# A change to a kernel

A Trainium2 kernel in Tile. Each change is traced through the code before it is run; then its result is given, and at the end why.

## The inputs

From the reference program:

~~~python
kernel_name = 'mk_adj_preln_d2_adj_1024_c7a37e'
def setup_inputs(seed: int = 0):
    np.random.seed(seed)
    _w = jnp.asarray
    def _rec_inputs():
        import jax
        import jax.numpy as jnp
        _gk = jax.random.key(seed)
        x = 7.22e-05 + 1 * jax.random.normal(jax.random.fold_in(_gk, 1), (2708, 1024), jnp.float32)
        _w = (1.0 + jnp.arange(2708, dtype=jnp.float32)) ** -0.5
        _w = _w / _w.mean()
        _pij = jnp.clip(0.0118168 * _w[:, None] * _w[None, :], 0.0, 1.0)
        _a = jax.random.uniform(jax.random.fold_in(_gk, 2), (2708, 2708)) < _pij
        adj = _a.astype(jnp.int32)
        return x, adj
    x, adj = _rec_inputs()
    def _L0_gnn_setup():
        import jax, jax.numpy as jnp
        import numpy as np
        N, D, O = (8192, 1024, 1024)
        key = jax.random.key(seed)
        ks = jax.random.split(key, 6)
        s = 1.0 / np.sqrt(D)
        x = jax.random.normal(ks[0], (N, D), dtype=jnp.float32)
        adj = jax.random.randint(ks[1], (N, N), 0, 2, dtype=jnp.int32)
        Wf = jax.random.normal(ks[2], (D, D), dtype=jnp.float32) * s
        Wg = jax.random.normal(ks[3], (D, D), dtype=jnp.float32) * s
        W = jax.random.normal(ks[4], (D, O), dtype=jnp.float32) * s
        bf = jnp.zeros((D,), dtype=jnp.float32)
        bg = jnp.zeros((D,), dtype=jnp.float32)
        bW = jnp.zeros((O,), dtype=jnp.float32)
        return {'x': x, 'adj': adj, 'Wf': Wf, 'bf': bf, 'Wg': Wg, 'bg': bg, 'W': W, 'bW': bW}
    _L0_gnn_all = _L0_gnn_setup()
    _L0_gnn_in = {k: v for k, v in _L0_gnn_all.items() if k in ('Wf', 'bf', 'Wg', 'bg', 'W', 'bW', )}
    del _L0_gnn_all
    def _L1_gnn_setup():
        import jax, jax.numpy as jnp
        import numpy as np
        N = 8192
        F_IN = 1024
        F_OUT = 1024
        ALPHA = 0.2
        NEG_INF = -9000000000000000.0
        key = jax.random.key(seed)
        k0, k1, k2, k3, k4 = jax.random.split(key, 5)
        input = jax.random.normal(k0, (N, F_IN), dtype=jnp.float32)
        W = jax.random.normal(k1, (F_IN, F_OUT), dtype=jnp.float32) * np.sqrt(2.0 / (F_IN + F_OUT)).astype(np.float32)
        a1 = jax.random.normal(k2, (F_OUT, 1), dtype=jnp.float32) * 0.05
        a2 = jax.random.normal(k3, (F_OUT, 1), dtype=jnp.float32) * 0.05
        adj = jax.random.randint(k4, (N, N), 0, 2, dtype=jnp.int32)
        return {'input': input, 'adj': adj, 'W': W, 'a1': a1, 'a2': a2}
    _L1_gnn_all = _L1_gnn_setup()
    _L1_gnn_in = {k: v for k, v in _L1_gnn_all.items() if k in ('W', 'a1', 'a2', )}
    del _L1_gnn_all
    return {
        "x": x,
        "adj": adj,
        "L0_gnn_Wf": _L0_gnn_in["Wf"],
        "L0_gnn_bf": _L0_gnn_in["bf"],
        "L0_gnn_Wg": _L0_gnn_in["Wg"],
        "L0_gnn_bg": _L0_gnn_in["bg"],
        "L0_gnn_W": _L0_gnn_in["W"],
        "L0_gnn_bW": _L0_gnn_in["bW"],
        "L1_gnn_W": _L1_gnn_in["W"],
        "L1_gnn_a1": _L1_gnn_in["a1"],
        "L1_gnn_a2": _L1_gnn_in["a2"],
    }
~~~

## The kernel

This version passes the check below. Parts that the changes do not touch are left out, as marked.

~~~python
from contextlib import ExitStack
import concourse.bass as bass
import concourse.tile as tile
from concourse import mybir
from concourse.masks import make_identity
from concourse._compat import with_exitstack
FP = mybir.dt.float32
BF = mybir.dt.bfloat16
I32 = mybir.dt.int32
AF = mybir.ActivationFunctionType
OP = mybir.AluOpType
AX = mybir.AxisListType
BIG = 2.0 ** 100
EPS = 1e-5
ALPHA = 0.2
P = 128
W = 512
B32 = 32
M1, M5, M6, M7, M3, M2, M4 = range(7)
BY_SCORES = (M1, M6, M5, M2, M7, M3, M4)
class InOrder:
    class Engine:
        def __init__(self, owner, engine):
            self.owner, self.engine = owner, engine
        def __getattr__(self, name):
            f = getattr(self.engine, name)
            def issue(*a, **k):
                i = f(*a, **k)
                return self.owner.tc.keep_in_program_order(i) if self.owner.hold else i
            return issue
    def __init__(self, tc):
        self.tc, self.nc, self.hold = tc, tc.nc, False
        self.vector = self.Engine(self, tc.nc.vector)
    def __getattr__(self, name):
        return getattr(self.nc, name)
# ... lines 36 to 51 left out
):
    nc = InOrder(tc)
    N, D = x.shape
    NC = D // P
    NH = NC // 2
    NP = N // W
    NM = P // 2
    NY = N - NP * W - P
# ... lines 60 to 62 left out
    F = W // P
    MONO, TINY = F * NP, F * NP + 1
    NT = TINY + 1
# ... lines 66 to 74 left out
    NCOL = sum(len(q) for q in pieces)
    HALF = first_col[1] + F
    col_of = {t: first_col[p] + i for p in reversed(range(NP)) for i, (t, _) in enumerate(pieces[p])}
    pairs = [(t, t + 1) for t in range(0, MONO, 2)]
    NQ = len(pairs)
    pair_of = {t: (t // 2, t % 2) for t in range(MONO)}
    LEFT = NQ
    units = pairs + [(MONO, TINY)]
    order_of_units = [(q, k) for k in range(2) for q in range(NQ)] + [(LEFT, 0), (LEFT, 1)]
    WX, HX = width[0], width[0] // 2
    consts = ctx.enter_context(tc.tile_pool(name="consts", bufs=1))
    slots = ctx.enter_context(tc.tile_pool(name="slots", bufs=54))
    strm = ctx.enter_context(tc.tile_pool(name="strm", bufs=12))
    gts = ctx.enter_context(tc.tile_pool(name="gts", bufs=1))
    stats = ctx.enter_context(tc.tile_pool(name="stats", bufs=4))
    psum = ctx.enter_context(tc.tile_pool(name="psum", bufs=8, space=bass.MemoryType.PSUM))
    dram = ctx.enter_context(tc.tile_pool(name="dram", bufs=1, space=bass.MemoryType.DRAM))
    def slot(name, shape=(P, WX), dt=FP):
        return slots.tile(list(shape), dt, tag="slot", name=name)
    def stream(name, shape=(P, D), dt=FP):
        return strm.tile(list(shape), dt, tag="strm", name=name)
    def in_16(o, i):
        n = o.shape[0]
        k = n // 16 * 16
        return [(o, i)] if n in (k, 1) or not k or i.shape[0] != n else [(o[:k], i[:k]), (o[k:], i[k:])]
    def load(o, i):
        for a, b in in_16(o, i):
            tc.keep_in_program_order(nc.sync.dma_start(a, b))
    def store(o, i):
        for a, b in in_16(o, i):
            nc.gpsimd.dma_start(a, b)
    def bank(name, shape=(P, W), dt=FP):
        return psum.tile(list(shape), dt, tag="bank", name=name)
    def both(name):
        return [gts.tile([P, NH * WX], FP, tag=f"gt{e}", name=f"{name}{e}") for e in range(2)]
    hs_d = [dram.tile([P, 8, NH, P], FP, name=f"hs_d{q}") for q in range(NQ)]
    groups = [[q, q + 1] for q in range(0, NQ, 2)]
    group_of = {q: (i, j) for i, g in enumerate(groups) for j, q in enumerate(g)}
    assert sorted(group_of) == list(range(NQ))
    hg_d = [[dram.tile([P, 7, len(g), W], FP, name=f"hg{l}_d{i}") for i, g in enumerate(groups)] for l in range(2)]
    hsl_d = dram.tile([P, 2, NH, P], FP, name="hsl_d")
    hgl_d = [dram.tile([P, 2, W + P], FP, name=f"hgl{l}_d") for l in range(2)]
    md_d = dram.tile([P, 7, NH, W], FP, name="md_d")
    wt_d = [dram.tile([P, 4, NH, W], FP, name=f"wt{l}_d") for l in range(2)]
    mk_d = [dram.tile([P, NQ + 1, 2, width[p]], BF, name=f"mk_d{p}") for p in range(NP)]
    x1_d = [dram.tile([P if t < TINY else NY, D], FP, name=f"x1_d{t}") for t in range(NT)]
    ident = consts.tile([P, P], FP, name="ident")
    make_identity(nc, ident)
    eps = consts.tile([P, 1], FP, name="eps")
    nc.vector.memset(eps, EPS)
    ones = consts.tile([P, P], FP, name="ones")
    nc.vector.memset(ones, 1.0)
    tinyT = consts.tile([P, 2, NH, B32], FP, name="tinyT")
    carry = consts.tile([P, 2, NH, P], FP, name="carry")
    flip = [0]
    def copy(o, i):
        flip[0] ^= 1
        (nc.vector.tensor_copy if flip[0] else nc.scalar.copy)(o, i)
    later, credit = [], [0.0]
    def put(us, go, fetch=None, takes_psum=False, ready=None):
        later.append([us, fetch, go, takes_psum, ready])
    def one():
        for it in later[:2]:
            if it[1]:
                it[1]()
                it[1] = None
        us, _, go = later.pop(0)[:3]
        go()
        return us
    def behind(us, psum_free=False):
        credit[0] = min(credit[0] + us, 2 * us)
        while later and credit[0] > 0 and (psum_free or not later[0][3]) and (not later[0][4] or later[0][4]()):
            credit[0] -= one()
    def flush():
        while later:
            one()
    wab = [consts.tile([P, D], FP, name=f"wab{k}") for k in range(2)]
    def row_to_all(v, t):
        load(t, bass.AP(tensor=v.tensor, offset=v.offset, ap=[[0, P], [1, D]]))
        return t
    junk = consts.tile([P, W], BF, name="junk")
    def dot(o, a, b, more=0.0):
        n = o.shape[0]
        part = stats.tile([P, 2], FP, name="part")
        for e in range(2):
            nc.vector.scalar_tensor_tensor(junk[:n], a[e], 1.0, b[e], op0=OP.mult, op1=OP.mult, accum_out=part[:n, e:e + 1])
        nc.vector.scalar_tensor_tensor(o, part[:n, 0:1], more, part[:n, 1:2], op0=OP.add, op1=OP.add)
    def halves(t):
        return [t[:, e * W:(e + 1) * W] for e in range(2)]
    def row_halves(name, from_stream=False):
        return halves(stream(name)) if from_stream else [slot(name)[:, :W] for _ in range(2)]
    def spread(o, cols):
        at = 0
        for g in range(0, len(cols), 4):
            ps = bank("sp_ps")
            w = 0
            for cl in cols[g:g + 4]:
                n = cl.shape[0]
                nc.tensor.transpose(ps[:, w:w + n], cl.to_broadcast([n, P]), ident[:n, :n])
                w += n
            copy(o[:, at:at + w], ps[:, :w])
            at += w
    def add(o, a, b):
        nc.vector.tensor_tensor(o, a, b, OP.add)
    def sub(o, a, b):
        nc.vector.tensor_tensor(o, a, b, OP.subtract)
    def columns_of(p, col):
        return [col[:n, i:i + 1] for i, (_, n) in enumerate(pieces[p])]
    def load_rows_of(t, o, a):
        for e in range(2):
            if t == TINY:
                nc.gpsimd.memset(o[e], 0.0)
            for ps, r in places[t]:
                load(o[e][ps], a[r:r + ps.stop - ps.start, e * W:(e + 1) * W])
    def by_quarters(a, r, e):
        return [(slice(B32 * g, B32 * g + NY), a[r:r + NY, e * W + g * P:e * W + (g + 1) * P]) for g in range(P // B32)]
    of_rows = {}
    def moments(t):
        n = t[0].shape[0]
        st = stats.tile([P, 2, 6], FP, name="bn")
        for e in range(2):
            nc.vector.bn_stats(st[:n, e], t[e])
        mv = stats.tile([P, 2], FP, name="mv")
        nc.vector.bn_aggr(mv[:n], st[:n].rearrange("p a b -> p (a b)"))
        rs = stats.tile([P, 2], FP, name="rs")
        nc.scalar.activation(rs[:n, :1], mv[:n, 1:2], AF.Sqrt, bias=eps[:n])
        of_rows[id(t)] = mv, rs
    def normalize(t, into=None):
        n = t[0].shape[0]
        if id(t) not in of_rows:
            moments(t)
        mv, rs = of_rows.pop(id(t))
        nc.vector.reciprocal(rs[:n, :1], rs[:n, :1])
        nc.vector.tensor_scalar(rs[:n, 1:], mv[:n, :1], rs[:n, :1], -1.0, op0=OP.mult, op1=OP.mult)
        for e in range(2):
            nc.scalar.activation((into or t)[e], t[e], AF.Relu, bias=rs[:n, 1:], scale=rs[:n, :1])
    def left_h(l, hm, ht):
        for e in range(2):
            store(hgl_d[l][:, e, :W], hm[e])
            for d in range(NH):
                g = slice(B32 * d, B32 * (d + 1))
                store(hgl_d[l][g, e, W:], ht[e][g, d * P:(d + 1) * P])
    def pair_h(l, q, ha, hb):
        n = P
        on = nc.vector if l else nc.gpsimd
        g1, g2 = stream("g1", (P, 2, W)), stream("g2", (P, 2, W))
        s1, s2, s3, s4 = g1[:n, 0], g1[:n, 1], g2[:n, 0], g2[:n, 1]
        on.tensor_tensor(s1, ha[1], hb[1], OP.add)
        on.tensor_tensor(s2, s1, ha[0], OP.subtract)
        on.tensor_tensor(s3, ha[0], ha[1], OP.subtract)
        on.tensor_tensor(s4, hb[0], s2, OP.subtract)
        i, j = group_of[q]
        for m, h in ((M1, ha[0]), (M2, hb[0]), (M4, hb[1])):
            store(hg_d[l][i][:n, m, j], h)
        store(hg_d[l][i][:n, M5:M6 + 1, j], g1[:n])
        store(hg_d[l][i][:n, M7:M3 + 1, j], g2[:n])
    u = consts.tile([P, NC], FP, name="u")
    v = consts.tile([P, NC], FP, name="v")
    c0 = consts.tile([P, 1], FP, name="c0")
    r_ = consts.tile([P, NCOL], FP, name="r")
    vb = [None, None]
    made, turned_tiles = set(), set()
    def make_pairs():
        xs, hT = {}, {}
        def fetch(q):
            xs[q] = []
            for t in units[q]:
                xs[q].append(row_halves("x"))
                load_rows_of(t, xs[q][-1], x)
        def norms(q):
            for k in range(2):
                normalize(xs[q][k])
        def rows(q):
            left_h(0, *xs[q]) if q == LEFT else pair_h(0, q, *xs[q])
        def turned(q, k, e):
            t = units[q][k]
            ps = bank("h_ps", (P, NH, P))
            for c in range(NH):
                nc.tensor.transpose(ps[:, c, :], xs[q][k][e][:, c * P:(c + 1) * P], ident)
            for i, (s, n) in enumerate(pieces[0]):
                if s == t:
                    o = first_h[e].rearrange("p (c i) -> p c i", c=NH)[:, :, i * P:i * P + n]
                    nc.vector.tensor_copy(o, ps[:, :, :n])
            return ps
        def transposes(q):
            if q == LEFT:
                two = stream("hsl", (P, 2, NH, P))
                for e in range(2):
                    nc.scalar.copy(two[:, e], turned(q, 0, e))
                    nc.scalar.copy(tinyT[:, e], turned(q, 1, e)[:, :, :B32])
                store(hsl_d.rearrange("p e c j -> p (e c j)"), two.rearrange("p e c j -> p (e c j)"))
            else:
                ts = [stream("hsT", (P, 2, NH, P)) for _ in range(4)]
                hT[q] = ts, lambda i: ts[i // 2][:, i % 2]
                for k, e, i in ((0, 0, 0), (0, 1, 3), (1, 0, 7), (1, 1, 6)):
                    nc.scalar.copy(hT[q][1](i), turned(q, k, e))
            turned_tiles.update(units[q])
        def sums(q):
            if q == LEFT:
                return
            ts, i = hT.pop(q)
            at = {m: i(k) for k, m in enumerate(BY_SCORES)}
            add(at[M5], i(7), at[M4])
            sub(at[M6], at[M5], at[M1])
            sub(at[M7], at[M1], i(7))
            sub(at[M3], at[M2], at[M6])
            for g, t in enumerate(ts):
                store(hs_d[q][:, 2 * g:2 * g + 2].rearrange("p m c j -> p (m c j)"), t.rearrange("p m c j -> p (m c j)"))
        def dots(q):
            for k, t in enumerate(units[q]):
                c = col_of[t]
                dot(r_[:, c:c + 1], xs[q][k], [vb[e][:, :W] for e in range(2)], c0)
                if t == MONO:
                    nc.gpsimd.dma_start(r_[:NM, HALF:HALF + 1], r_[NM:, c:c + 1])
        def drop(q, what):
            seen.setdefault(q, set()).add(what)
            if len(seen[q]) == 2:
                xs.pop(q)
        def last(q):
            sums(q)
            drop(q, "sums")
            made.add(q)
        def bias(q):
            dots(q)
            drop(q, "dots")
        seen = {}
        put_norms = lambda q: put(4.2, lambda: norms(q), lambda: fetch(q))
        put_rows = lambda q: put(0.5, lambda: rows(q))
        put_dots = lambda q: put(3.2, lambda: bias(q), ready=lambda: vb[0] is not None)
        todo = [0, 1, LEFT] + list(range(2, NQ))
        put_norms(todo[0])
        for i, q in enumerate(todo):
            if i + 1 < len(todo):
                put_norms(todo[i + 1])
            put_rows(q)
            put(0.5, lambda q=q: transposes(q), takes_psum=True)
            if i > 1:
                put_dots(q)
            put(2.7 if q != LEFT else 0.0, lambda q=q: last(q))
            if i == 1:
                put_dots(todo[0])
                put_dots(todo[1])
    def make_until(q):
        while min(q, NQ - 1) not in made:
            one()
    def load_rows(w, c, name):
        t = stream(name)
        load(t, w[c * P:(c + 1) * P, :])
        return t
    wgT, wfT, M, m_left = [None, None], {}, {}, {}
    def fetch_wg(b):
        return [load_rows(wg, 4 * b + i, "wg") for i in range(4)]
    def transposed_wg(b, ws):
        wgT[b] = [slot(f"wgT{c}_{b}")[:, :W] for c in range(NC)]
        turn = lambda ps, c, i: nc.tensor.transpose(ps[:, i * P:(i + 1) * P], ws[i][:, c * P:(c + 1) * P], ident)
        if b == 0:
            ps = [bank("wT_ps") for _ in range(NC)]
            for i in range(4):
                for c in range(NC):
                    turn(ps[c], c, i)
            for c in range(NC):
                copy(wgT[b][c], ps[c])
            return
        for c in range(NC):
            ps = bank("wT_ps")
            for i in range(4):
                turn(ps, c, i)
            nc.scalar.copy(wgT[b][c], ps)
    def bias_of_g(i, ws):
        dot(u[:, i:i + 1], halves(ws[i % 4]), halves(bfb))
    def transposed_wf(a):
        wt = rows_of_wf.pop(a)
        wfT[a] = [slot(f"wfT{a}_{e}", (P, NH, P)) for e in range(2)]
        for e in range(2):
            ps = bank("wT_ps", (P, NH, P))
            for c in range(NH):
                nc.tensor.transpose(ps[:, c, :], wt[:, e * W + c * P:e * W + (c + 1) * P], ident)
            nc.scalar.copy(wfT[a][e], ps)
        dot(v[:, a:a + 1], halves(wt), halves(bgb))
    def side_of_q(m, k, s):
        m_left[m, k] = s
        store(md_d[:, m, k, :], s)
    def half_row_of_M(a, b):
        ps = bank("M_ps")
        for c in range(NC):
            nc.tensor.matmul(ps, wfT[a][c // NH][:, c % NH, :], wgT[b][c], start=(c == 0), stop=(c == NC - 1))
        M[a, b] = slot(f"M{a}_{b}")[:, :W]
        nc.scalar.copy(M[a, b], ps)
        if b == 0:
            side_of_q(M1 if a < NH else M2, a % NH, M[a, b])
    def left_of_q(k):
        a11, a12, a21, a22 = M.pop((k, 0)), M.pop((k + NH, 0)), M.pop((k, 1)), M.pop((k + NH, 1))
        s1, s2, s4 = (slot(f"ms{i}")[:, :W] for i in range(3))
        add(s1, a21, a22)
        side_of_q(M5, k, s1)
        sub(s2, s1, a11)
        side_of_q(M6, k, s2)
        sub(s4, a12, s2)
        side_of_q(M3, k, s4)
        sub(a21, a11, a21)
        side_of_q(M7, k, a21)
        side_of_q(M4, k, a22)
# ... lines 377 to 382 left out
    later[0][1]()
    later[0][1] = None
    bfb = row_to_all(bf, wab[0])
    transposed_wg(0, ws)
# ... lines 387 to 402 left out
    for k in range(NH):
        for a in (k, k + NH):
            half_row_of_M(a, 1)
            wfT.pop(a)
            behind(5.5, True)
        left_of_q(k)
    while not turned_tiles.issuperset(t for t, _ in pieces[0]):
        one()
    picks = []
    for name, gs in (("pick_lo", (0, 1)), ("pick_hi", (0, 2, 3))):
        t = consts.tile([P, P], FP, name=name)
# ... lines 414 to 419 left out
        picks.append(t)
    def accumulate(left, right, K, h, order, then, evict, name, prepare={}, rate=0.0, by_k=False, more={}):
        acc = {}
        at = {M1: "x", M2: "x", M5: "y", M3: "y", M6: "z", M7: "z", M4: "v" if by_k else "z"}
        for m in order:
            start = at[m] not in acc
            if start:
                acc[at[m]] = [bank(f"{name}{at[m]}{d}") for d in range(NH)]
            ps = [t[:, :h] for t in acc[at[m]]]
            for k, d in ([(k, d) for k in range(K) for d in range(NH)] if by_k else
                         [(k, d) for d in range(NH) for k in range(K)]):
                nc.tensor.matmul(ps[d], left(m, k, d), right(m, k), start=(start and k == 0),
                                 stop=(k == K - 1 and m not in more), skip_group_check=True)
                if by_k and d == NH - 1 and k % 3 == 2:
                    behind(rate)
                if by_k and d == NH - 1 and k == K // 2 and (m, k) in more:
                    more[m, k]()
                if not by_k and k == K - 1:
                    evict[m](d, ps[d])
                    behind(rate)
            if by_k:
                if m in more:
                    more[m](ps)
                for d in range(NH):
                    evict[m](d, ps[d])
                behind(rate)
            if m in prepare:
                prepare[m]()
            if m in then:
                then[m]()
    def in_pairs(name):
        return [slot(f"{name}_{g}", (P, 2, HX)) for g in range(2)]
    def project_q(p, then={}):
        w = width[p]
        h = w // 2
        R = first_h if p == 0 else both("hT")
        lo, hi = (t.rearrange("p (c i) -> p c i", c=NH) for t in R)
        o = 0
        for t, n in pieces[p]:
            if p == 0:
                break
            for e, side in enumerate((lo, hi)):
                s = side[:, :, o:o + n]
                if t == TINY:
                    nc.scalar.copy(s, tinyT[:, e, :, :NY])
                elif t == MONO:
                    load(s, hsl_d[:, e, :, NM:])
                else:
# ... lines 468 to 474 left out
        def second():
            for g in range(2):
                sub(lo[:, 2 * g:2 * g + 2, :h], hi[:, 2 * g:2 * g + 2, h:w], T1[g][:, :, :h])
        def fourth():
            sub(hi[:, :, :h], hi[:, :, :h], lo[:, :, :h])
        B = [in_pairs(f"B{m}") for m in range(7)]
        m1, m15, u2 = in_pairs("m1"), in_pairs("m15"), in_pairs("u2")
        part = lambda t, d: t[d // 2][:, d % 2, :h]
        L = {}
        def left(m, k, d):
            if m not in L:
                L.clear()
                if p == 0:
                    L[m] = [m_left.pop((m, k)) for k in range(NH)]
                else:
                    two = [stream(f"md{m}", (P, 2, W)) for _ in range(2)]
                    for g in range(2):
                        load(two[g], md_d[:, m, 2 * g:2 * g + 2, :])
                    L[m] = [two[k // 2][:, k % 2] for k in range(NH)]
            return L[m][k][:, d * P:(d + 1) * P]
        def right(m, k):
            return {M1: lo[:, k, :h], M2: hi[:, k, :h], M3: hi[:, k, h:w], M5: T1[k // 2][:, k % 2, :h],
                    M6: lo[:, k, :h], M7: lo[:, k, h:w], M4: hi[:, k, :h]}[m]
        def plus(o, a, bias, b):
            nc.vector.scalar_tensor_tensor(o, a, bias, b, op0=OP.add, op1=OP.add)
        def sides(m):
            for g in range(2):
                i = lambda t: t[g][:, :, :h]
                if m == M3:
                    sub(i(B[M5]), i(u2), i(B[M1]))
                elif m == M7:
                    sub(i(B[M6]), i(B[M3]), i(B[M5]))
                    sub(i(B[M7]), i(B[M3]), i(u2))
                else:
                    sub(i(B[M4]), i(B[M2]), i(B[M6]))
# ... lines 510 to 517 left out
        accumulate(left, right, NH, h, (M1, M2, M5, M6, M3, M7, M4), then, evict, "q",
                   {M1: second, M2: fourth, M3: lambda: sides(M3), M7: lambda: sides(M7), M4: lambda: sides(M4)},
                   rate=1.2 if p == 0 else 1.5)
        return B
    mk_sb = {}
    def mask_maker(p):
        r0, w = base[p], width[p]
        NG, NB = P // B32, W // B32
        tail = -(-(w - W) // B32)
        raw, neg = {}, {}
        def columns(q):
            if q < LEFT:
                return [[start_of_tile(t) + P * g for g in range(NG)] for t in pairs[q]]
            return [[base[g // 2] + W + g % 2 * B32 for g in range(NG)], [base[2] + W] * NG]
        def fetch(q):
            a = stream("adj_i", (P, NB, 2, B32), I32)
            b = slot("adj_t", (P, tail, 2, B32), I32) if tail else None
            raw[q] = a, b
            c0, c1 = columns(q)
            def square_rows(t, blocks, g, k, r, j, n):
                load(t[B32 * g:B32 * (g + 1), :, k] if k is not None else
                     t[B32 * g:B32 * (g + 1)].rearrange("p b k c -> p b (k c)"),
                     adj[r:r + blocks * B32, j:j + n].rearrange("(b r) j -> r b j", r=B32))
            for t, blocks, r in ((a, NB, r0), (b, tail, r0 + W)):
                for g in range(NG if t is not None else 0):
                    if q < LEFT:
                        square_rows(t, blocks, g, None, r, c0[g], 2 * B32)
                    else:
                        for k, c in enumerate((c0, c1)):
                            square_rows(t, blocks, g, k, r, c[g], B32)
        def convert(q):
            a, b = raw.pop(q)
            neg[q] = []
            for t, blocks in ((a, NB), (b, tail)):
                if t is not None:
                    m = slot("nm", (P, 2, blocks, B32), BF)
                    nc.vector.tensor_scalar(m, t.rearrange("p b k c -> p k b c"), 0.0, -BIG, op0=OP.is_le, op1=OP.mult)
                    neg[q].append(m)
        def turn(q, k):
            if k == 0:
                mk_sb[p, q] = slot("mask", (P, 2, WX), BF)
            mk = mk_sb[p, q]
            m = neg[q]
            nc.vector.transpose(mk[:, k, :W].rearrange("p (s g r) -> p g s r", s=F, g=NG),
                                m[0][:, k].rearrange("p (g s) c -> p g s c", g=NG))
            if tail:
                nc.vector.transpose(mk[:, k, W:W + tail * B32].rearrange("p (b r) -> p b r", r=B32), m[1][:, k])
            if k == 1:
                neg.pop(q)
                store(mk_d[p][:, q], mk[:, :, :w])
        return fetch, convert, turn
    makers = [mask_maker(p) for p in range(NP)]
    def first_masks(p, step):
        fetch, convert, turn = makers[p]
        if step == 0:
            fetch(0)
            fetch(1)
        elif step == 1:
            convert(0)
        else:
            turn(0, 0)
            turn(0, 1)
    def load_mask(p, q, k):
        mt = slot("maskl", (P, WX), BF)
        w = width[p]
        load(mt[:, :w], mk_d[p][:, q, k, :])
        return mt
    def column_max(p, acc, between=None):
        m = stats.tile([P, 5], FP, name="mcol")
# ... lines 587 to 599 left out
    def inverse_sums(p, acc):
        w = width[p]
        r = slot("rr")
        for o in range(0, w, w // 2):
            ps = bank("sum_ps")[:, :w // 2]
            nc.tensor.matmul(ps, ones, acc[:, o:o + w // 2], start=True, stop=True)
            nc.vector.reciprocal(r[:, o:o + w // 2], ps)
        return r
    exps, LAG = [0], 2
    def exps_until(n):
        while exps[0] < n:
            one()
    def total(p, sm, s, n, start):
        w = width[p]
        if start:
            nc.vector.tensor_copy(sm[:, :w], s[:, :w])
        else:
            add(sm[:n, :w], sm[:n, :w], s[:n, :w])
    def aggregate(l, p, S, sm, then={}, rate=3.0):
        w = width[p]
        h = w // 2
        lo, hi = slice(0, h), slice(h, w)
        T1 = [slot("T1", (P, 2, HX)) for _ in range((NQ + 1) // 2)]
        t1 = lambda q: T1[q // 2][:, q % 2, :h]
        wa_ = lambda q: S[pairs[q][0]]
        wb_ = lambda q: S[pairs[q][1]]
        exps_until(NQ)
        for q in range(NQ):
            sub(t1(q), wa_(q)[:, hi], wa_(q)[:, lo])
        def second():
            exps_until(2 * NQ + 2 + LAG)
            for q in range(NQ):
                sub(wa_(q)[:, hi], wb_(q)[:, hi], wa_(q)[:, hi])
            for q in range(NQ):
                sub(wa_(q)[:, lo], wb_(q)[:, hi], t1(q))
        def fourth():
            for q in range(NQ):
                sub(wb_(q)[:, lo], wb_(q)[:, lo], wa_(q)[:, lo])
        hc = {}
        def left(m, q, d):
            i, j = group_of[q]
            if (m, i) not in hc:
                hc[m, i] = stream("hc", (P, 2, W))
                load(hc[m, i], hg_d[l][i][:, m])
            return hc[m, i][:, j, d * P:(d + 1) * P]
        def left_over(ps, e, s, start=False):
            two = stream("hl", (P, W + P))
            load(two, hgl_d[l][:, e])
            for d in range(NH):
                nc.tensor.matmul(ps[d], two[:, d * P:(d + 1) * P], S[MONO][:, s], start=start, stop=False,
                                 skip_group_check=True)
            for d in range(NH):
                g = slice(B32 * d, B32 * d + NY)
                nc.tensor.matmul(ps[d], two[g, W:], S[TINY][g, s], start=False, stop=True, skip_group_check=True)
        def into_m15():
            ps = [bank(f"gw{d}")[:, :h] for d in range(NH)]
            left_over(ps, 1, hi, True)
            for d in range(NH):
                add(get("m15", d), ps[d], get("m15", d))
        def right(m, q):
            if m == M5:
                return t1(q)
            s = wa_(q) if m in (M1, M6, M7) else wb_(q)
            return s[:, hi if m in (M3, M7) else lo]
        G = [None, None]
        tmp = {}
        part = lambda t, d: t[d // 2][:, d % 2, :h]
        def g(e, d, s):
            if G[0] is None:
                G[:] = both("gT")
            return G[e].rearrange("p (c i) -> p c i", c=NH)[:, d, s]
        def get(name, d):
            if name not in tmp:
                tmp[name] = in_pairs(name)
            return part(tmp[name], d)
# ... lines 675 to 682 left out
        of = lambda e, s: G[e].rearrange("p (c i) -> p c i", c=NH)[:, :, s]
        by = lambda s, k: inverse[0][:, s].rearrange("p (o i) -> p o i", o=1).to_broadcast([P, NH, k])
        def scale():
            for e, s, k in ((0, slice(0, w), w), (1, hi, h)):
                nc.gpsimd.tensor_tensor(of(e, s), of(e, s), by(s, k), OP.mult)
        accumulate(left, right, NQ, h, (M1, M5, M2, M6, M3, M7, M4), then, evict, "g",
                   {M5: second, M2: fourth, M3: lambda: inverse.append(inverse_sums(p, sm)), M7: scale}, rate=rate,
                   by_k=True, more={M2: lambda ps: left_over(ps, 0, lo), M3: lambda ps: left_over(ps, 0, hi),
                                    M4: lambda ps: left_over(ps, 1, lo), (M7, NQ // 2): into_m15})
        nc.vector.tensor_tensor(of(1, lo), of(1, lo), by(lo, h), OP.mult)
        return [t.rearrange("p (c i) -> p c i", c=NH) for t in G]
    w_in = [w0, w1]
    def right_of_W(l, k, los, his):
        b11, b12, b21, b22 = los[:, :W], los[:, W:], his[:, :W], his[:, W:]
        t1 = slot("wT1")[:, :W]
        sub(t1, b12, b11)
        sub(b12, b22, b12)
        sub(b22, b22, t1)
        sub(b21, b21, b22)
        for i, s in enumerate((t1, b22, b12, b21)):
            store(wt_d[l][:, i, k, :], s)
    def load_W(l, m):
        ts = [stream("w", (P, 2, W)) for _ in range(2)]
        for g, t in enumerate(ts):
            if m in (M1, M2, M3):
                r, c = (2 * g * P, 0) if m == M1 else ((2 * g + NH) * P, 0 if m == M2 else W)
                load(t, w_in[l][r:r + 2 * P, c:c + W].rearrange("(k p) o -> p k o", p=P))
            else:
                load(t, wt_d[l][:, {M5: 0, M6: 1, M7: 2, M4: 3}[m], 2 * g:2 * g + 2, :])
        return [ts[k // 2][:, k % 2] for k in range(NH)]
    def project(l, p, G, finish, then={}, by_pair=False, rate=2.0):
        col = lambda i: [t[:, :, i * P:(i + 1) * P] for t in G]
        todo = [(full(p)[i], full(p)[i + 1], col(i), col(i + 1)) for i in range(0, F, 2)]
# ... lines 716 to 724 left out
        start_of([t for g in todo for t in g[:2]] + ([other] if other else []))
        lefts = []
        for ta, tb, (a11, a12), (a21, a22) in todo:
            s = [slot(f"ps{i}", (P, NH, P)) for i in range(4)]
# ... lines 729 to 731 left out
            sub(s[3], a12, s[1])
            lefts.append({M1: a11, M2: a12, M5: s[0], M6: s[1], M7: s[2], M3: s[3], M4: a22})
        acc1 = {}
        def for_other(m, w_):
# ... lines 736 to 739 left out
            for k in range(NH):
# ... lines 741 to 744 left out
                for g in range(P // B32):
                    nc.tensor.matmul(ps[B32 * g:B32 * (g + 1)], G[e][:, k, W:W + B32], w_[k][:, g * P:(g + 1) * P],
                                     start=(start and k == 0), stop=(k == NH - 1), skip_group_check=True)
            t = acc1.setdefault("t", slot("pt1"))[:, :ps.shape[1]] if m != M2 else None
            if m == M1:
                nc.scalar.copy(t, ps)
            elif m == M2:
                finish(other, 0, ps)
            elif m == M3:
                add(t, ps, t)
                finish(other, 1, t)
        copy1 = nc.vector.tensor_copy if by_pair and l == 0 else nc.scalar.copy
        for group, left in (zip([[t] for t in todo], [[t] for t in lefts]) if by_pair else [(todo, lefts)]):
            acc, tmp = {}, {}
            for m in (M1, M2, M5, M6, M3, M7, M4):
                start = m in (M1, M5, M6)
                w_ = ws.pop(m) if m in ws else load_W(l, m)
                which = "x" if m in (M1, M2) else "y" if m in (M5, M3) else "z"
                for i, (ta, tb, _, _) in enumerate(group):
# ... lines 764 to 773 left out
                    if m == M1:
                        copy1(t(M1), ps)
                    elif m == M2:
                        finish(ta, 0, ps)
                    elif o is None:
                        add(t(m), ps, t(M1))
                    elif join is None:
                        add(t(o), ps, t(o))
                        finish(tb if m != M3 else ta, 0 if m == M4 else 1, t(o))
                    else:
                        finish(tb if m != M3 else ta, 0 if m == M4 else 1, ps)
                    if join and m == M6:
                        join(tb, 1, t(M5))
                        join(ta, 1, t(M6))
                        join(tb, 0, t(M1))
                    behind(rate)
                if other and m in (M1, M2, M5, M3):
                    for_other(m, w_)
                if m in then:
                    then.pop(m)()
    wa = consts.tile([P, 2, NC], FP, name="wa")
    f = [consts.tile([P, n], FP, name=f"f{k}") for k, n in enumerate((NCOL, NT))]
    f2s = consts.tile([P, NT], FP, name="f2s")
    for k in range(2):
        nc.vector.memset(f[k], 0.0)
    def prepare_W():
        ab, rows = [], {}
        def fetch(l, k):
            if l == 1 and not ab:
                for k2, a in enumerate((a1, a2)):
                    row_to_all(a, wab[k2])
                ab.extend(halves(t) for t in wab)
            rows[l, k] = [load_rows(w_in[l], c, "w_rows") for c in (k, k + NH)]
        def go(l, k):
            two = rows.pop((l, k))
            if l == 1:
                for i, c in enumerate((k, k + NH)):
                    for j in range(2):
                        dot(wa[:, j, c:c + 1], halves(two[i]), ab[j])
            right_of_W(l, k, *two)
        for l in range(2):
            for k in range(NH):
                put(2.7 if l == 0 else 8.0, lambda l=l, k=k: go(l, k), lambda l=l, k=k: fetch(l, k))
    def spread_wa():
        for k in range(2):
            spread(wab[k], [wa[:, k, c:c + 1] for c in range(NC)])
    known = set()
    mx = [None] * NP
    def once(q, k):
        return NY if units[q][k] == TINY else P
    def raise_max(p, q, k, mk):
        w, n = width[p], once(q, k)
        if mx[p] is None:
            mx[p] = slot(f"mx{p}")
            nc.gpsimd.memset(mx[p], -2 * BIG)
        t = units[q][k]
        nc.vector.scalar_tensor_tensor(mx[p][:n, :w], mk[:n], f[1][:n, t:t + 1], mx[p][:n, :w], op0=OP.add, op1=OP.max)
    def put_max(p, q):
        for k in range(2):
            mk = []
            put(0.7, lambda k=k, mk=mk: raise_max(p, q, k, mk[0][:, :width[p]]),
                lambda k=k, mk=mk: mk.append(load_mask(p, q, k)))
    def scores(p, B):
        w = width[p]
        h = w // 2
        lo, hi = slice(0, h), slice(h, w)
        fetch, convert, turn = makers[p]
        rb = slot("rb")
        spread(rb, columns_of(p, r_[:, first_col[p]:]))
        acc = slot("acc")
        S = [None] * NT
        rate = (0.6, 1.0, 0.65, 0.65, 0.65)[p]
        lefts = {}
        def product(q, m, ps, start):
            n, i = P, BY_SCORES.index(m)
            if i % 2 == 0:
                t = stream("As", (P, 2, NH, P))
                lefts[q] = t
                k = min(2, 7 - i)
                load(t[:, :k].rearrange("p m c j -> p (m c j)"),
                     hs_d[q][:, i:i + k].rearrange("p m c j -> p (m c j)"))
            for c in range(NH):
                nc.tensor.matmul(ps[:n, :h], lefts[q][:, i % 2, c, :n], B[m][c // 2][:, c % 2, :h],
                                 start=(start and c == 0), stop=(c == NH - 1), skip_group_check=True)
        def finish(q, s, k):
            n, mk = once(q, k), mk_sb[p, q]
            nc.vector.scalar_tensor_tensor(s[:, :w], s[:, :w], 0.0, mk[:, k, :w], op0=OP.max, op1=OP.add)
            if q == 0 and k == 0:
                nc.vector.tensor_copy(acc[:, :w], s[:, :w])
            else:
                nc.vector.tensor_tensor(acc[:n, :w], acc[:n, :w], s[:n, :w], OP.max)
            if q in known:
                raise_max(p, q, k, mk[:n, k, :w])
        def last(q, sb, Z, m1):
            n = P
            product(q, M4, Z, False)
            add(sb[:n, lo], Z[:n, :h], m1[:n, lo])
            finish(q, sb, 1)
            mk_sb.pop((p, q))
            behind(rate, True)
        nc.hold = True
        left_over = None
        for q in range(NQ):
            n = P
            make_until(q + 2)
            if q + 2 <= LEFT:
                fetch(q + 2)
            sa, sb = slot("Sa"), slot("Sb")
            S[pairs[q][0]], S[pairs[q][1]] = sa, sb
            X, Y, Z = (bank(f"s{k}") for k in "xyz")
            m1, t = slot("sm1"), slot("st")
            product(q, M1, X, True)
            for s in (lo, hi):
                add(m1[:n, s], X[:n, :h], rb[:n, s])
            if left_over:
                left_over()
            product(q, M6, Z, True)
            add(t[:n, lo], Z[:n, :h], m1[:n, hi])
            behind(rate, True)
            product(q, M5, Y, True)
            add(t[:n, hi], Y[:n, :h], m1[:n, hi])
            if q + 1 <= LEFT:
                convert(q + 1)
            behind(rate, True)
            product(q, M2, X, False)
            add(sa[:n, lo], X[:n, :h], rb[:n, lo])
            if q + 1 <= LEFT:
                turn(q + 1, 0)
            behind(rate, True)
            product(q, M7, Z, False)
            add(sb[:n, hi], Z[:n, :h], t[:n, hi])
            if q + 1 <= LEFT:
                turn(q + 1, 1)
            behind(rate, True)
            product(q, M3, Y, False)
            add(sa[:n, hi], Y[:n, :h], t[:n, lo])
            finish(q, sa, 0)
            behind(2 * rate, True)
            left_over = lambda q=q, sb=sb, Z=Z, m1=m1: last(q, sb, Z, m1)
        sm, st = slot("Sa"), slot("Sb")
        S[MONO], S[TINY] = sm, st
        X, Y, Z = (bank(f"s{k}") for k in "xyz")
        m1, zs = slot("sm1"), slot("sz")
        t = stream("As", (P, 2, NH, P))
        load(t.rearrange("p e c j -> p (e c j)"), hsl_d.rearrange("p e c j -> p (e c j)"))
        def part(ps, e, m, start):
            for c in range(NH):
                nc.tensor.matmul(ps[:, :h], t[:, e, c], B[m][c // 2][:, c % 2, :h], start=(start and c == 0),
                                 stop=(c == NH - 1), skip_group_check=True)
        part(X, 0, M1, True)
# ... lines 924 to 929 left out
        nc.scalar.copy(zs[:, :h], Z[:, :h])
        part(X, 1, M2, False)
        add(sm[:, lo], X[:, :h], rb[:, lo])
        behind(rate, True)
        part(Y, 0, M5, True)
        part(Y, 1, M3, False)
        add(sm[:, hi], Y[:, :h], m1[:, hi])
        finish(LEFT, sm, 0)
        for s, pick in zip((lo, hi), picks):
            V = bank("sv")
            nc.tensor.matmul(V[:, :h], pick, zs[:, :h], start=True, stop=True)
            add(st[:, s], V[:, :h], rb[:, s])
        finish(LEFT, st, 1)
        mk_sb.pop((p, LEFT))
        behind(rate, True)
        nc.hold = False
        return S, acc
    def softmax(p, S, m):
# ... lines 948 to 950 left out
        def step(q, k):
            s = S[units[q][k]]
            sub(s[:, :w], s[:, :w], mb[:, :w])
            nc.scalar.activation(s[:, :w], s[:, :w], AF.Exp)
        order = order_of_units
        exps[0] = 0
        def go(i):
            if i < len(order):
                step(*order[i])
            if i >= LAG:
                q, k = order[i - LAG]
                total(p, sm, S[units[q][k]], once(q, k), i == LAG)
            exps[0] += 1
        later[:0] = [[1.4, None, (lambda i=i: go(i)), False, None] for i in range(len(order) + LAG)]
        return sm
    def shifts1(p, between=None):
# ... lines 967 to 969 left out
        z, m, c, d = (stats.tile([P, 5], FP, name=nm)[:, :k] for nm in ("z", "m1", "none", "m2"))
        nc.vector.tensor_add(z, f1, top)
        nc.vector.tensor_scalar(c, top, -BIG / 2, None, op0=OP.is_ge)
        nc.vector.tensor_scalar(d, top, -BIG / 2, -BIG, op0=OP.is_lt, op1=OP.mult)
        nc.vector.scalar_tensor_tensor(m, z, ALPHA, z, op0=OP.mult, op1=OP.max)
# ... lines 975 to 980 left out
    def rows_done(t, xt):
        done_rows[t] = xt
        def dots(k):
            c = t if k else col_of[t]
            dot(f[k][:, c:c + 1], done_rows[t], halves(wab[k]))
            if k == 1:
                nc.vector.tensor_scalar(f2s[:, t:t + 1], f[1][:, t:t + 1], ALPHA, None, op0=OP.mult)
            elif t == MONO:
                nc.gpsimd.dma_start(f[0][:NM, HALF:HALF + 1], f[0][NM:, c:c + 1])
        q, k = pair_of.get(t, (LEFT, t - MONO))
        mine = units[q]
        whole = all(s in done_rows for s in mine)
        if panel_of[t] == NP - 1:
            done_rows[t] = row_halves("h_last")
            normalize(xt, done_rows[t])
            if whole and q == NQ - 1:
                tc.keep_in_program_order(nc.scalar.activation(stats.tile([P, 1], FP, name="warm"), eps, AF.Exp))
# ... lines 998 to 1000 left out
            if whole:
                if q == NQ - 1:
                    got["zm"] = shifts1(0, lambda: pair_h(1, q, *(done_rows[s] for s in pairs[q])))
                else:
# ... lines 1005 to 1008 left out
        def met():
            known.add(q)
            for p in range(NP):
                if generated[p] > q:
                    put_max(p, q)
        put(1.5, lambda: moments(xt))
        put(0.5, lambda: normalize(xt))
        put(1.6, lambda: dots(0))
        put(1.6, lambda: dots(1))
        if whole and q == LEFT:
            put(0.0, lambda: left_h(1, *(done_rows[s] for s in mine)))
            put(0.0, met)
        elif whole:
            put(2.7, lambda: pair_h(1, q, *(done_rows[s] for s in pairs[q])))
            put(0.0, met)
    def halves_of_tiny(name):
        t = slot(name)[:, :2 * P].rearrange("p (e j) -> p e j", e=2)
        nc.gpsimd.memset(t, 0.0)
        return [t[:, e] for e in range(2)]
    def bias_of_W(o, n, k):
        return bass.AP(tensor=bw.tensor, offset=bw.offset + o, ap=[[0, n], [1, k]])
    def finish0(p):
        xs, seen = {}, {}
        def start(ts):
            for t in ts:
                if p == NP - 1:
                    first_mask[t] = load_mask(0, *pair_of[t])
# ... lines 1036 to 1047 left out
        def go(t, e, c):
            add(xs[t][e], c, xs[t][e])
            if t == TINY:
                for ps, o in by_quarters(x1_d[t], 0, e):
                    store(o, xs[t][e][ps])
            else:
                store(x1_d[t][:, e * W:(e + 1) * W], xs[t][e])
            seen[t] = seen.get(t, 0) + 1
            if seen[t] == 2 and t == TINY:
                put(0.5, lambda: rows_of_tiny())
            elif seen[t] == 2:
                rows_done(t, xs[t])
        def rows_of_tiny():
            xs[TINY] = row_halves("x_res")
            for e in range(2):
                nc.gpsimd.memset(xs[TINY][e], 0.0)
                for ps, _ in places[TINY]:
                    nc.gpsimd.dma_start(xs[TINY][e][ps], x1_d[TINY][:, e * W:(e + 1) * W])
            rows_done(TINY, xs[TINY])
        def join(t, e, c):
            add(xs[t][e], xs[t][e], c)
# ... lines 1069 to 1071 left out
    before, spreaded = {}, []
    def scores_before():
        w = width[0]
        f1b = slot("f1b")
        def go(q, mk):
            n, t = P, pairs[q][0]
            before[t] = slot("P")
            s = before[t][:n, :w]
            nc.scalar.activation(s, f1b[:n, :w], AF.Identity, bias=f2s[:n, t:t + 1], scale=ALPHA)
            nc.vector.scalar_tensor_tensor(s, f1b[:n, :w], f[1][:n, t:t + 1], s, op0=OP.add, op1=OP.max)
            add(s, s, mk[0][:n, :w])
        spread(f1b, columns_of(0, f[0][:, first_col[0]:]))
        for q in range(NQ):
            if panel_of[pairs[q][0]] < NP - 1 and panel_of[pairs[q][1]] < NP - 1:
                mk = []
                put(1.8, lambda q=q, mk=mk: go(q, mk), lambda q=q, mk=mk: mk.append(load_mask(0, q, 0)))
    def take_max(p):
        got["m"] = column_max(p, got["acc"])
    def take_softmax(p):
        got["sm"] = softmax(p, got["S"], got["m"])
    B = project_q(0, {M1: lambda: first_masks(0, 0), M2: lambda: first_masks(0, 1), M7: lambda: first_masks(0, 2)})
    G = {}
    for p in range(NP):
        got["S"], got["acc"] = scores(p, B)
        generated[p] = NQ + 1
        S = got["S"]
        hooks = {M1: lambda p=p: take_max(p), M2: lambda p=p: take_softmax(p)}
        if p + 1 < NP:
            B = project_q(p + 1, hooks)
        else:
            project(0, p - 1, G.pop(p - 1), finish0(p - 1), hooks)
            scores_before()
        then = {M5: prepare_W} if p == 0 else {}
# ... lines 1105 to 1112 left out
        if p < NP - 2:
            project(0, p, G.pop(p), finish0(p), {M1: lambda p=p: first_masks(p + 1, 0),
                                                 M5: lambda p=p: first_masks(p + 1, 1),
                                                 M7: lambda p=p: first_masks(p + 1, 2)})
    flush()
    project(0, NP - 1, G.pop(NP - 1), finish0(NP - 1), by_pair=True, rate=0.0)
    def weights1(p, z, m, shift):
        w = width[p]
        ub, vb1, sm = slot("ub"), slot("vb1"), slot("sm")
        def spreads():
            spread(ub, columns_of(p, z))
            spread(vb1, columns_of(p, m))
# ... lines 1125 to 1129 left out
        S = [None] * NT
        order = order_of_units
        exps[0] = 0
        def go(i, mk):
            if i < len(order):
                q, k = order[i]
                n, t = P, units[q][k]
                if p == 0 and t in before:
                    S[t] = before.pop(t)
                    s = S[t][:n, :w]
                    sub(s, s, mb[:n, :w])
                else:
                    if p == 0 and not spreaded:
                        spreads()
                        spreaded.append(True)
# ... lines 1145 to 1155 left out
        for i in range(len(order) + LAG):
            mk = []
            front.append([2.1, (lambda i=i, mk=mk: mk.append(load_mask(p, *order[i])))
                          if i < len(order) and not (p == 0 and units[order[i][0]][order[i][1]] in before) else None,
                          (lambda i=i, mk=mk: go(i, mk)), False, None])
        later[:0] = front
        return S, sm
    def finish1(p):
        xs = {}
        def start(ts):
            for t in ts:
                if t == TINY:
                    xs[t] = halves_of_tiny("x1_res")
                    for e in range(2):
                        for ps, i in by_quarters(x1_d[t], 0, e):
                            load(xs[t][e][ps], i)
                    continue
                xs[t] = row_halves("x1_res", p < NP - 1)
                for e in range(2):
                    load(xs[t][e], x1_d[t][:, e * W:(e + 1) * W])
        def go(t, e, c):
            o = slot("o")[:, :c.shape[1]]
            nc.scalar.activation(o, c, AF.Relu)
            add(xs[t][e], xs[t][e], o)
            if t == TINY:
                for ps, to in by_quarters(out, places[t][0][1], e):
                    store(to, xs[t][e][ps])
                return
            for ps, r in places[t]:
                store(out[r:r + ps.stop - ps.start, e * W:(e + 1) * W], xs[t][e][ps])
        return start, None, go
    def take_shifts(p):
        flush()
        got["zm"] = shifts1(p)
    def take_weights(p):
        got["P"] = weights1(p, *got["zm"])
    take_weights(0)
    for p in range(NP):
        S, sm = got["P"]
        then = {}
        if p + 1 < NP:
            then = {M3: lambda p=p: take_shifts(p + 1), M7: lambda p=p: take_weights(p + 1)}
        g = aggregate(1, p, S, sm, then, rate=4.0)
        project(1, p, g, finish1(p), by_pair=(p == NP - 1), rate=1.7)
_INS = ["x", "adj", "L0_gnn_Wf", "L0_gnn_bf", "L0_gnn_Wg", "L0_gnn_bg", "L0_gnn_W", "L0_gnn_bW",
        "L1_gnn_W", "L1_gnn_a1", "L1_gnn_a2"]
_OUTS = [((2708, 1024), "float32")]
def kernel(**inputs):
# ... lines 1204 to 1210 left out
    for name in _INS:
        a = _np.ascontiguousarray(inputs[name])
        arrays[f"in_{name}_dram"] = a
        args.append(nc.dram_tensor(f"in_{name}_dram", a.shape, _mybir.dt.from_np(a.dtype), kind="ExternalInput").ap())
    for i, (shape, dtype) in enumerate(_OUTS):
        dt = _mybir.dt.from_np(_np.dtype(dtype))
        args.append(nc.dram_tensor(f"out_{i}_dram", shape, dt, kind="ExternalOutput").ap())
# ... lines 1218 to 1223 left out
~~~

## The check

Each version is built for the chip and then run in the instruction-level simulator with its race detector on. The run must end, and the outputs must be finite and agree with the reference within bounds. A version can fail by a data race, a semaphore race, a deadlock, NaN or inf, wrong values, a read of memory that it has not written, or a refusal by the build. The simulator fills memory that was never written with NaN and refuses most reads of bytes that still belong to an earlier tile. Tile gives a tile its slot at its first write; tiles of one tag take their slots in the order in which the code first writes them, while other ready work may be reordered; a deadlock over slots is found when the kernel is built.

## Change 1, to the kernel above

~~~diff
--- before.py
+++ after.py
@@ -233,7 +233,9 @@
     c0 = consts.tile([P, 1], FP, name="c0")
     r_ = consts.tile([P, NCOL], FP, name="r")
     vb = [None, None]
+    in_scores, now = [False], [0]
     made, turned_tiles = set(), set()
+    fresh = {}
     def make_pairs():
         xs, hT = {}, {}
         def fetch(q):
@@ -273,6 +275,8 @@
             if q == LEFT:
                 return
             ts, i = hT.pop(q)
+            if in_scores[0]:
+                fresh[q] = ts
             at = {m: i(k) for k, m in enumerate(BY_SCORES)}
             add(at[M5], i(7), at[M4])
             sub(at[M6], at[M5], at[M1])
@@ -307,7 +311,8 @@
             if i + 1 < len(todo):
                 put_norms(todo[i + 1])
             put_rows(q)
-            put(0.5, lambda q=q: transposes(q), takes_psum=True)
+            put(0.5, lambda q=q: transposes(q), takes_psum=True,
+                ready=lambda q=q: not in_scores[0] or q == LEFT or q <= now[0] + 1)
             if i > 1:
                 put_dots(q)
             put(2.7 if q != LEFT else 0.0, lambda q=q: last(q))
@@ -842,11 +847,13 @@
         spread(rb, columns_of(p, r_[:, first_col[p]:]))
         acc = slot("acc")
         S = [None] * NT
-        rate = (0.6, 1.0, 0.65, 0.65, 0.65)[p]
+        rates = (0.6, 1.0, 0.65, 0.65, 0.65)
         lefts = {}
         def product(q, m, ps, start):
             n, i = P, BY_SCORES.index(m)
-            if i % 2 == 0:
+            if q in fresh:
+                lefts[q] = fresh[q][i // 2]
+            elif i % 2 == 0:
                 t = stream("As", (P, 2, NH, P))
                 lefts[q] = t
                 k = min(2, 7 - i)
@@ -870,12 +877,14 @@
             add(sb[:n, lo], Z[:n, :h], m1[:n, lo])
             finish(q, sb, 1)
             mk_sb.pop((p, q))
+            fresh.pop(q, None)
             behind(rate, True)
-        nc.hold = True
+        nc.hold = in_scores[0] = True
         left_over = None
         for q in range(NQ):
-            n = P
-            make_until(q + 2)
+            n, now[0] = P, q
+            make_until(q + 1)
+            rate = 1.7 if NQ - 1 not in made else rates[p]
             if q + 2 <= LEFT:
                 fetch(q + 2)
             sa, sb = slot("Sa"), slot("Sb")
~~~

### Trace

1. The hunks in order.
   - Hunk 1 adds the Python state `in_scores`, `now` and `fresh`.
   - Hunk 2 has `sums(q)` record its four `hsT` tiles (tag `strm`, 12 slots) in `fresh[q]` once scores have begun.
   - Hunk 3 gives the `transposes` entry a `ready` test.
   - Hunk 4 turns `rate` into `rates` and lets `product` read `fresh[q][i // 2]` instead of loading an `As` tile from `hs_d[q]`.
   - Hunk 5 pops `fresh` in `last`, sets `in_scores` and `now`, replaces `make_until(q + 2)` by `make_until(q + 1)`, and chooses `rate` per trip. No new semaphore or PSUM tag appears.

2. Sizes. N=2708 and W=512 give NP=5, F=4, MONO=20, TINY=21, NY=20, NT=22, NQ=10 and LEFT=10. The queue order from `todo` is 0, 1, LEFT, 2 to 9. For i>1 each q contributes norms(next), rows(q), transposes(q), dots(q), last(q).

3. Are the names bound before use? The three objects are created before `make_pairs`, and `scores` only mutates them. `rate` is local to `scores`, and `last` closes over it. The first `behind(rate, True)` in the loop follows its assignment. `nc.hold = in_scores[0] = True` sets both, and `nc.hold = False` later leaves `in_scores` true. That matters only for transposes and `last` entries still queued. At q=8, `make_until(9)` empties them, so none reaches a later panel.

4. Does a `fresh` tile hold the operand the load used to bring? The old load put `hs_d[q][:, i:i + k]`, i even, into `t[:, :k]`, and product i read index `i % 2`. The store writes `hs_d[q][:, 2 * g:2 * g + 2]` from `ts[g]`.
   - M1 is i=0: `ts[0][:, 0]`. M6 is i=1: `ts[0][:, 1]`.
   - M2 is i=3: `ts[1][:, 1]`. M4 is i=6: `ts[3][:, 0]`.
   
   The shape is (P, 2, NH, P) FP in both cases, and TensorE reads SBUF. Index 7 (`ts[3][:, 1]`) is not read by any product. The values match.

5. Are those bytes final before the matmul? `transposes` fills indices 0, 3, 7 and 6 by `nc.scalar.copy`. `sums` then writes M5, M6, M7 and M3 before its stores. `product(q, ...)` comes after `make_until(q)` of the previous trip. For trip 0, `make_until(1)` also implies 0, which is earlier in `todo`. Tile sees the writes and matmul reads on the same tiles and orders them. The stores and the matmuls both only read.

6. Could `fresh[q]` appear halfway through q's products? Transposes(q) may run from trip q-1 on, and `make_until(q)` in that trip finishes it. If transposes(q) ran before scores but `last(q)` after, all four tiles are simply recorded early. A pair finished before scores is absent from `fresh` and takes the old load path. No mixture arises.

7. Can `ready` stop the queue for ever? `one()` ignores `ready`, and `make_until` uses `one()`. `behind` merely leaves its loop. At q=1, `now[0]`=1 admits transposes(2); at q=8 it admits 9; at q=9 `min(10, 9)` is already made. Progress is assured.

8. Does `strm` exceed 12? A middle trip, q=5, counts live tiles in program order. At its start pair 4, if it is fresh, needs only `ts[3]`, since M1 to M3 were issued: 1. Pair 5: 4. `adj_i` for 6: 1. That is 6.
   - If rows(6) is still due, `g1` and `g2` make 8 and end with their stores.
   - Transposes(6) adds 4, making 10 with `g1` and `g2` gone. `fetch(7)` makes 11.
   - Product M1 of 5 follows, then `last(4)` makes the last read for pair 4: 10.
   - If norms(8) has already run, the `behind` inside `last` may run rows(7): `g1`, `g2` make 12.

9. Can that 12 become 13? The next queue head is transposes(7), and 7 <= 5+1 is false, so `behind` stops. No `As` tile is taken for a fresh pair. `convert(6)` then frees one `adj_i`. The next trip begins again at 6. So the peak is exactly 12 of 12. Every predecessor's last access is already written when the new tile is first written, hence no circular wait over this tag.

10. The edges of that count. In a first trip without fresh pairs, at most two or so `As` tiles replace the four held ones, beside one early `fresh` set, two `adj_i` and two `g` tiles: about 10. At q=8 pairs 8 and 9 are held with masks 9 and 10, and no further rows follow. At q=9 only pair 9 and the tail of 8 remain. The `As` tile of LEFT comes afterwards.

11. Does delayed preparation overrun `slots` (54)? The x rows now stay one trip longer. At trip 6, near its end: B 14, S 14, x rows of 8 and 9 8, `vb` about 2, `rb` and `acc` 2, `sm1` and `st` 2 or 3, masks 3, `nm` 2, `adj_t` 1 or 2. The sum is about 50. At trip 7 two more S tiles come but one x pair (4) has gone. The maximum stays under 54, although lines in `project_q` and where `vb` is made are left out.

12. Are the bias columns ready? `spread(rb, ...)` for panel 0 precedes `make_until` in both versions, and preparation before scores is unchanged because `not in_scores[0]` holds. For panels 1 to 4 dots(q) precedes last(q) in the queue, so all ten are done by trip 8. `project_q(1)` reads `hs_d` after all stores, in program order, on tracked DRAM tiles.

13. PSUM. Transposes inside `make_until` find only Z of the previous pair live from the previous trip; each `h_ps` bank is copied out before the next need. X, Y, Z and one or more `h_ps` fit 8 banks. Two engines on one bank would be the hazard the Trainium skill's "PSUM — Partial Sum Buffer" warns of, and Tile orders those accesses.

14. Is `fresh` stale for a later panel? `last(q)` pops it after M4. The call for q=9 is presumably in the omitted lines after `part(X, 0, M1, True)`; it must come before S is used. That call also does `mk_sb.pop` and is needed by the passing code.

15. Weighing. The riskiest new access is the long hold of `fresh[q]` and `fresh[q + 1]` together with two `adj_i` and `g1`, `g2`, which fills `strm` to 12. It is closed by `ready=... q <= now[0] + 1`, with `ts[3]` the only leftover of the older pair. No fault was found; the remaining doubt is the exact fit and the omitted lines. The forecast is a pass.

Verdict before the run: it passes the check (chance of passing: 83 in 100).

### Result

The version passed the check. It also gave the right result on a Trainium2 chip.

## Why change 1 passed

A near version deadlocked:

~~~text
DeadlockException: Deadlock detected!
Tile mcol_10773 (needed by I-10774, InstMemset from kernel.py::28) is waiting for a slot of tag 'mcol' (without tag= or offset=, a tile's tag is its name) of pool 'stats' (bufs=4); all of that tag's slots are held by mcol_2869, mcol_5045, mcol_7095, mcol_9178.
Tile adj_i_2020 (needed by I-2022, InstDMACopy from kernel.py::102) is waiting for a slot of tag 'strm' of pool 'strm' (bufs=12); all of that tag's slots are held by adj_i_1848, hsT_1679, hsT_1680, hsT_1681, hsT_1682, hsT_1812, hsT_1813, hsT_1814, hsT_1815, hsT_1984, hsT_1985, hsT_1987.
[cut]
~~~

From that version to this one:

~~~diff
--- before.py
+++ after.py
@@ -234,5 +234,5 @@
     r_ = consts.tile([P, NCOL], FP, name="r")
     vb = [None, None]
-    in_scores = [False]
+    in_scores, now = [False], [0]
     made, turned_tiles = set(), set()
     fresh = {}
@@ -312,5 +312,6 @@
                 put_norms(todo[i + 1])
             put_rows(q)
-            put(0.5, lambda q=q: transposes(q), takes_psum=True)
+            put(0.5, lambda q=q: transposes(q), takes_psum=True,
+                ready=lambda q=q: not in_scores[0] or q == LEFT or q <= now[0] + 1)
             if i > 1:
                 put_dots(q)
@@ -882,5 +883,5 @@
         left_over = None
         for q in range(NQ):
-            n = P
+            n, now[0] = P, q
             make_until(q + 1)
             rate = 1.7 if NQ - 1 not in made else rates[p]
~~~

The tight place is tag `strm`, 12 slots. `fresh[q] = ts` keeps a pair's four `hsT` tiles until its products have read them. In a middle trip, pair q holds 4, pair q+1 holds 4 and two `adj_i` hold 2. That is 10, and `g1`, `g2` of the next `rows` make 12. What may not be added is the `hsT` tiles of pair q+2. `behind` honours `ready`, and `q <= now[0] + 1` stops it at that `transposes`. `one()` ignores `ready`, so `make_until(q + 1)` still makes progress.

The near version has `fresh` and `make_until(q + 1)` but no `ready` on its `transposes` entries. Its message lists hsT_1679 to 1682, hsT_1812 to 1815, hsT_1984, 1985 and 1987, and adj_i_1848: 4 + 4 + 3 + 1 = 12, with adj_i_2020 waiting. These are likely three successive pairs. The third set has three members because `transposes` writes indices 0, 3, 7 and 6, so `ts[2]` is first written in `sums`. Loads go through `keep_in_program_order`, so later loads likely queue behind the blocked mask load; the full cycle is cut. The mcol line is likely a follower.

The deciding rule is the stated slot rule together with the code: first writes of one tag take slots in written order, and a tile keeps its slot until its last reader.

The trace in hindsight. The forecast was right. Steps 8 and 9 decided it: they count `strm` to 12 and name the guard that stops `transposes(7)` in trip 5.

Step 8, "Transposes(6) adds 4", is false: it adds 3, and `sums(6)` adds the fourth by writing `ts[2]`. The later 10 and 12 stand as upper bounds once `last(6)` has run.

Step 10, "At q=9 only pair 9 and the tail of 8 remain", is false: the `adj_i` of unit 10 is also held until `convert(10)`, so the start count is 6.

Step 12, "dots(q) precedes last(q) in the queue", is false for pairs 0 and 1: their dots are put after `last(1)`. They still come before the entries of pairs 2 to 9, so all are done by trip 8.

Step 14 rests on left-out lines for the pop of pair 9. Step 10's "about 10" and step 11's `vb` "about 2" are guesses. The build settles that both pools suffice; the exact `slots` peak is not shown.

To carry over. When a change keeps streamed tiles alive until a later consumer, count the tag's slots with the deferred work queue run as far ahead as its conditions allow, and find the condition that stops the next set of tiles.
